# A change to a kernel

A Trainium2 kernel in raw Bass. Each change is traced through the code before it is run; then its result is given, and at the end why.

## The inputs

From the reference program:

~~~python
kernel_name = 'mk_adaln_attn_ffn_d1_seqx_r8_79da38'
~~~

The reference program's inputs, by name, type and shape:

~~~text
x: float32 [8, 128, 512]
itok_Bx16_0_63: int32 [8, 16]
itok_B_207_1644: int32 [8]
itok_B_1_14: int32 [8]
L0_cond_Wq: float32 [4096, 512]
L0_cond_Wk: float32 [1024, 512]
L0_cond_Wv: float32 [1024, 512]
L0_cond_Wo: float32 [512, 4096]
L0_cond_q_norm_w: float32 [128]
L0_cond_k_norm_w: float32 [128]
L0_cond_k_cache: float32 [64, 32, 8, 128]
L0_cond_v_cache: float32 [64, 32, 8, 128]
L0_attn_w_gate: float32 [1376, 512]
L0_attn_w_up: float32 [1376, 512]
L0_attn_w_down: float32 [512, 1376]
L0_cond2_weight: float32 [16, 512, 512]
L0_ffn_packed_w: int32 [131072]
L0_ffn_packed_b: int32 [256]
L0_ffn_scale_w: float32 []
L0_ffn_scale_b: float32 []
~~~

## The kernel

This version passes the check below. Parts that the changes do not touch are left out, as marked.

~~~python
import math
from contextlib import ExitStack
import concourse.bass as bass
from concourse import mybir
F32 = mybir.dt.float32
F32R = mybir.dt.float32r
BF16 = mybir.dt.bfloat16
I32 = mybir.dt.int32
U32 = mybir.dt.uint32
U16 = mybir.dt.uint16
ALU = mybir.AluOpType
ACT = mybir.ActivationFunctionType
P = 128
B, S, DM = 8, 128, 512
D, HQ, HK = 128, 32, 8
# ... lines 16 to 25 left out
STEPS = HK * B
# ... lines 27 to 29 left out
FI = 1376
DROP = FI // 2
FCH = [(i * P, min(P, FI - i * P)) for i in range((FI + P - 1) // P)]
# ... lines 33 to 37 left out
W_PIECES = [(slice(0, 2), slice(0, GQ)), (slice(2, NK), slice(0, GQ)), (slice(0, NK), slice(GQ, GW))]
WO_HALVES = [slice(0, REP // 2), slice(REP // 2, REP)]
ALL_BANKS = range(len(BANKS3))
LAST_BANK = len(BANKS3) - 1
# ... lines 42 to 46 left out
STEP_SIZES = (650.0, 900.0, 1200.0)
# ... lines 48 to 50 left out
ALL_ADDED = STEPS
TAIL = STEPS - 3
WG_FREE = (STEPS - 6, STEPS - 4, STEPS - 3, STEPS - 2)
FIRST = 3
# ... lines 55 to 65 left out
def wait(eng, sem, n):
    if n > 0:
        eng.wait_ge(sem, n)
def at_most(n):
    return min(n, STEPS)
def aligned(at):
    return -(-at // 32) * 32
def product3(pe, out, left, right, start, stop):
    pe.matmul(out, left[0], right[0], start=start, stop=False)
    pe.matmul(out, left[0], right[1], start=False, stop=False)
    return pe.matmul(out, left[1], right[0], start=False, stop=stop)
def adaln_attn_ffn(nc, xt, xn, lens, pages, ids, wqkv, wo, qw, kw, kc, vc, wg, wu, wd, wa, pw, pb, scales,
                   consts, out):
    with ExitStack() as whole:
        def semaphore(name):
            return whole.enter_context(nc.semaphore(name))
# ... lines 82 to 88 stand in the diff
        pages_in = semaphore("pages_in")
# ... lines 90 to 102 left out
        wo_lo_done = [semaphore(f"wo_lo_done{n}") for n in range(2)]
# ... lines 104 to 110 stand in the diff
        mask_done = semaphore("mask_done")
# ... lines 112 to 148 left out
        acc_added = semaphore("acc_added")
# ... lines 150 to 152 left out
        with ExitStack() as phase1:
            sb = tensors(phase1)
            ps = lambda name, n: phase1.enter_context(nc.psum_tensor(name, [P, n], F32))
# ... lines 156 to 224 left out
        wd_in = semaphore("wd_in")
        wa_in = semaphore("wa_in")
        xn_in = semaphore("xn_in")
        out_done = semaphore("out_done")
        wu_hi_done = semaphore("wu_hi_done")
# ... lines 230 to 236 stand in the diff
        upped = semaphore("upped")
        silu_done = semaphore("silu_done")
# ... lines 239 to 252 stand in the diff
        x1_turned = semaphore("x1_turned")
# ... lines 254 to 265 left out
        res_done = semaphore("res_done")
# ... lines 267 to 270 left out
        with ExitStack() as phase2:
            sb = tensors(phase2)
            ps = lambda name, n: phase2.enter_context(nc.psum_tensor(name, [P, n], F32))
            gu_ps = [ps(f"gu_ps{j}", 1536) for j in (1, 0)][::-1]
            turn2_ps, out_ps = ps("turn2_ps", 512), ps("out_ps", 512)
            NF = len(FCH)
            def placed(at):
                def place(name, shape, dt=F32, size=4):
                    here = nc.alloc_sbuf_tensor_at(name, [P, *shape], dt, offset=at[0])
                    at[0] = aligned(at[0] + math.prod(shape) * size)
                    return here
                return place
            def twice(at, name, shape):
                return [nc.alloc_sbuf_tensor_at(name + kind, [P, *shape], dt, offset=at)
                        for kind, dt in (("_raw", F32), ("_lo", F32R))]
            big = NK * FI * 4
            wg_raw, wg_lo = twice(weights_at, "wg", [NK, FI])
            wg_hi = nc.alloc_sbuf_tensor_at("wg_hi", [P, NK, FI], F32R, offset=weights_at + big)
            wu_raw, wu_lo = twice(weights_at + 2 * big, "wu", [NK, FI])
# ... lines 290 to 319 stand in the diff
            assert rest[0] <= small_at
            small = placed([phase1_end])
            scl = small("scl", [2])
            ids_sb = small("ids_sb", [B], I32)[0:1, :]
            sum_m = [small(f"sum_m{j}", [1]) for j in range(2)]
# ... lines 325 to 337 stand in the diff
            was = with_last(wa_sb, "wa", [NK, DM])
            assert last_at[0] <= weights_at + 2 * big
            turn_pss = [turn2_ps[:, :], gu_ps[0][:, 0:512]]
            out_pss = [out_ps[:, :], gu_ps[0][:, 512:1024]]
            HALVES = [slice(0, DM // 2), slice(DM // 2, DM)]
            down_last_ps = [gu_ps[0][:, 512:512 + DM // 2], gu_ps[1][:, 0:DM // 2]]
            turn_last_ps = [gu_ps[0][:, 0:DM // 2], gu_ps[1][:, 512:512 + DM // 2]]
            adapted_last_ps = [gu_ps[0][:, 1024:1024 + DM // 2], gu_ps[1][:, 1024:1024 + DM // 2]]
            def own(i):
# ... lines 347 to 355 stand in the diff
                def _(sp):
# ... lines 357 to 361 left out
                    for n, (ks, cols) in enumerate(W_PIECES):
                        sp.dma_start(w_raw[:, ks, cols], wqkv[0, :, ks, cols]).then_inc(w0_in[n], 16)
# ... lines 364 to 383 left out
                    sp.wait_ge(kv_projected, STEPS - B + 1)
                    sp.dma_start(wg_raw[:, 2:NK, :], wg[:, 2:NK, :]).then_inc(wg_in[1], 16)
                    sp.wait_ge(kv_projected, STEPS)
                    sp.dma_start(wu_raw[:, :, :], wu).then_inc(wu_in, 16)
# ... lines 388 to 398 stand in the diff
                        t = own(b)
# ... lines 400 to 405 left out
                        if not t:
                            wait(sp, res_done, b)
# ... lines 408 to 414 stand in the diff
                @block.gpsimd
                def _(pool):
# ... lines 417 to 421 left out
                    pool.tensor_scalar(idx[:, 0, :], pages_i[:, :], float(PSIZE * HK), cst[:, C_LANE:C_LANE + 1],
                                       ALU.mult, ALU.add).then_inc(idx_ready, 1)
# ... lines 424 to 453 left out
                    def norms(s, b):
                        wait(pool, squares_done, s + 1)
                        pool.tensor_tensor(ss_eps[:, :], ss[:, :], eps[:, :], ALU.add).then_inc(eps_added, 1)
# ... lines 457 to 460 left out
                    def step(s, b, g):
# ... lines 462 to 464 left out
                        if live(s + 3):
# ... lines 466 to 482 stand in the diff
# ... lines 483 to 486 left out
                        pool.tensor_tensor(x1s[t][:, :], x1s[t][:, :], xns[t][:, :], ALU.add).then_inc(x1_done, 1)
                    def add_bias(i):
                        t = own(i)
                        wait(pool, x1_done, i + 1)
                        pool.tensor_tensor(xns[t][:, :], x1s[t][:, :], bias[:, :], ALU.add).then_inc(x1b_done, 1)
# ... lines 492 to 496 left out
                    def add_int4(i):
# ... lines 498 to 512 stand in the diff
# ... lines 513 to 520 left out
                    def signed_weights():
                        lo, hi = slice(0, D // 2), slice(D // 2, D)
# ... lines 523 to 528 left out
                    def table(n, group, part):
# ... lines 530 to 533 left out
                        to = ((qa, qb), (ka, kb))[n][part]
# ... lines 535 to 554 left out
# ... lines 555 to 561 stand in the diff
                    last_tile(B - 1)
                @block.tensor
                def _(pe):
# ... lines 565 to 634 left out
                    def values(s, b, j):
                        if j == 0:
                            wait(pe, v_lo_done, s + 1)
                            if s == 0:
                                wait(pe, kv_copied, FIRST)
                        wait(pe, p_lo_done[j], s + 1)
                        at = (b + j) % 2
# ... lines 642 to 645 left out
                    def project_o(s, b, g):
# ... lines 647 to 653 stand in the diff
                            at = slice(h * P, (h + 1) * P)
                            last = product3(pe, proj_ps[:, :], (ot_hi[:, at], ot_lo[:, at]),
# ... lines 656 to 662 left out
                    def step(s, b, g):
# ... lines 664 to 731 left out
                    def front(i):
# ... lines 733 to 739 stand in the diff
                            last = pe.transpose(front_ps[i][:, k * P:(k + 1) * P], acc[:, i, k * P:(k + 1) * P], ident)
                        last.then_inc(c_turned, 1)
                    def products(j, w, bank, ks):
                        at, n = BANKS3[bank]
# ... lines 744 to 748 left out
                    def gate(i, bank, ks=range(NK)):
                        first, end = (1, 0) if i == 1 else (0, LAST_BANK)
# ... lines 751 to 772 left out
                    def turn_h(i, n):
# ... lines 774 to 813 stand in the diff
# ... lines 814 to 857 left out
                    def turn_y(i):
# ... lines 859 to 865 stand in the diff
# ... lines 866 to 874 left out
                    def second_tile(i):
# ... lines 876 to 878 left out
                        up(i, 2)
                        for n in ALL_JOBS:
                            turn_h(i - 1, n)
                        pe.wait_ge(wd_in, 2 * 16)
                        down(i - 1)
                        gate(i + 1, 1)
                        turn_x1(i - 1)
# ... lines 886 to 970 left out
                def _(act):
# ... lines 972 to 1120 left out
                    def steps_ahead():
# ... lines 1122 to 1154 left out
                        split_x(4)
# ... lines 1156 to 1173 stand in the diff
                        wait(act, h_turned[n], i + 1)
# ... lines 1175 to 1185 stand in the diff
                        wait(act, downed, i + 1)
                        if i == 0:
                            act.wait_ge(unpacked, UNPACKED)
                        act.activation(x1s[t][:, :], out_pss[t], ACT.Copy).then_inc(down_copied, 1)
                    def copy_x1(i):
# ... lines 1191 to 1193 left out
                        act.activation(x1s[t][:, :], turn_pss[t], ACT.Copy).then_inc(x1_copied, 1)
                    def copy_y(i):
# ... lines 1196 to 1202 stand in the diff
                        wait(act, y_turned, i + 1)
                        act.activation(ys[t][:, :], turn_pss[t], ACT.Copy).then_inc(yt_copied, 1)
                        wait(act, yt_copied, i + 1)
                        act.activation(yt_his[t][:, :], ys[t][:, :], ACT.Copy).then_inc(yt_hi_done, 1)
                    def scale_int4(i):
                        t = own(i)
                        wait(act, int4_done, i + 1)
                        act.activation(ys[t][:, :], out_pss[t], ACT.Copy, scale=scl[:, 0:1]).then_inc(int4_scaled, 1)
# ... lines 1211 to 1216 stand in the diff
                        copy_down(i - 1)
                        copy_x1(i - 1)
                        silu(i + 1)
                        magnitudes(i + 1)
                        copy_y(i - 1)
                        if i + 2 < B:
                            front(i + 2)
                    def copy_y_last(half):
                        wait(act, adapted, B + half)
                        at = HALVES[half]
                        act.activation(ys[1][:, at], adapted_last_ps[half], ACT.Copy).then_inc(y_copied, 1)
                    def round_y_last(half):
                        wait(act, y_turned, B + half)
                        at = HALVES[half]
                        act.activation(yt_his[1][:, at], turn_last_ps[half], ACT.Copy).then_inc(yt_hi_done, 1)
# ... lines 1232 to 1248 left out
                    act.activation(warm[:, :], eps[:, 0:1], ACT.Sin)
# ... lines 1250 to 1255 stand in the diff
                    for i in range(1, B - 1):
# ... lines 1257 to 1259 left out
                def _(dve):
# ... lines 1261 to 1265 left out
                    def split_w(g, n):
                        ks, cols = W_PIECES[n]
                        wait(dve, w_hi_done[n], g + 1)
                        dve.tensor_tensor(w_lo[:, ks, cols], w_raw[:, ks, cols], w_hi[:, ks, cols].bitcast(F32),
                                          ALU.subtract).then_inc(w_lo_done[n], 1)
# ... lines 1271 to 1277 left out
                    lo, hi = slice(0, D // 2), slice(D // 2, D)
# ... lines 1279 to 1285 stand in the diff
                        wait(dve, ropeq_done, s)
# ... lines 1287 to 1292 left out
                    def add_q(s, b):
                        wait(dve, ropeq_parts, s + 1)
                        dve.tensor_tensor(rot_q[:, b % 2, :, :], rot_q[:, b % 2, :, :], rot_b[:, 0:REP, :], ALU.add)\
                            .then_inc(ropeq_done, 1)
# ... lines 1297 to 1303 stand in the diff
                        wait(dve, kv_copied, s + 1)
# ... lines 1305 to 1357 left out
                    def split_probs(s, b, j):
                        wait(dve, p_hi_done[j], s + 1)
                        at = (b + j) % 2
# ... lines 1361 to 1366 left out
                    def add_up(s, b):
# ... lines 1368 to 1374 left out
                        added.then_inc(acc_added, 1)
                    def tables(n, group):
# ... lines 1377 to 1382 left out
                        dve.scalar_tensor_tensor(ta[:, bs, lo], cosines[:, bs, :], factor, w_of(lo), ALU.mult, ALU.mult)
# ... lines 1384 to 1390 stand in the diff
                                          ALU.subtract).then_inc(xt_lo_done, 1)
# ... lines 1392 to 1419 left out
                    def step(s, b):
# ... lines 1421 to 1426 left out
                        normalise(s + 1, b1, (1,))
# ... lines 1428 to 1433 stand in the diff
                        split_new_k(s + 2)
# ... lines 1435 to 1440 stand in the diff
# ... lines 1441 to 1532 left out
                    def second_late_step(s, b):
# ... lines 1534 to 1538 left out
                        pick_guess(0, 2)
# ... lines 1540 to 1545 stand in the diff
                    def split_gate(s, slot):
                        piece = WG_LO_AT.get(s, (None, None))[slot]
                        if piece is not None:
                            k, half = piece // 2, piece % 2
                            at = slice(half * (FI // 2), (half + 1) * (FI // 2))
# ... lines 1551 to 1561 left out
                    def then(instruction):
                        picks[0] += 1
                        instruction.then_inc(picked, 1)
# ... lines 1565 to 1599 stand in the diff
                        after()
# ... lines 1601 to 1606 left out
                        after()
# ... lines 1608 to 1618 stand in the diff
                        dve.wait_ge(upped, i + 1)
# ... lines 1620 to 1626 stand in the diff
# ... lines 1627 to 1629 left out
# ... lines 1630 to 1646 stand in the diff
                                after()
                                then(dve.tensor_tensor(found[:, :], found[:, :], taken[:, :], ALU.bitwise_or))
                                if bit:
                                    after()
# ... lines 1651 to 1657 stand in the diff
                            after()
                            then(dve.tensor_tensor_scan(rank, equal, equal, 0.0, ALU.add, ALU.bypass))
                            after()
                            then(dve.scalar_tensor_tensor(equal, rank, room[:, :], equal, ALU.is_gt, ALU.mult))
# ... lines 1662 to 1668 stand in the diff
                        dve.wait_ge(xn_last_in, 16)
                        wait(dve, downed, B + half)
                        dve.tensor_tensor(x1s[1][:, at], down_last_ps[half], xns[1][:, at], ALU.add)\
                            .then_inc(x1_last_done, 1)
                    def copy_x1_last(half):
                        wait(dve, x1_turned, B + half)
                        dve.tensor_copy(x1t_last[:, HALVES[half]], turn_last_ps[half]).then_inc(x1_last_copied, 1)
                    def split_y_last(half):
                        at = HALVES[half]
# ... lines 1678 to 1724 left out
                    for s in range(TAIL + 1):
# ... lines 1726 to 1732 left out
                        else:
                            step(s, b)
# ... lines 1735 to 1747 stand in the diff
# ... lines 1748 to 1783 left out
        wd=np.asarray(L0_attn_w_down).T,
# ... lines 1785 to 1797 left out
~~~

## The check

Each version is built for the chip and then run in the instruction-level simulator with its race detector on. The run must end, and the outputs must be finite and agree with the reference within bounds. A version can fail by a data race, a semaphore race, a deadlock, NaN or inf, wrong values, a read of memory that it has not written, or a refusal by the build. The simulator fills memory that was never written with NaN and refuses most reads of bytes that still belong to an earlier tile.

## Change 1, to the kernel above

~~~diff
--- before.py
+++ after.py
@@ -82,7 +82,9 @@
         def tensors(stack):
             return lambda name, shape, dt=F32: stack.enter_context(nc.sbuf_tensor(name, shape, dt))
         sb = tensors(whole)
+        acc_at = aligned(nc.sbuf_base)
         acc = sb("acc", [P, B, DM])
+        assert nc.sbuf_base == acc_at + B * DM * 4
         cst = sb("cst", [P, C_KEY])
         ident = cst[:, C_ID:C_ID + P]
         const_in = semaphore("const_in")
@@ -104,7 +106,7 @@
         setup_dve = semaphore("setup_dve")
         setup_pool = semaphore("setup_pool")
         sines_done = semaphore("sines_done")
-        tables_done = [semaphore(f"tables_done{n}") for n in range(2)]
+        tables_done = semaphore("tables_done")
         pool_tables_done = [semaphore(f"pool_tables_done{n}") for n in range(2)]
         filled = semaphore("filled")
         signed_done = semaphore("signed_done")
@@ -230,7 +232,6 @@
         wu_lo_done = semaphore("wu_lo_done")
         unpacked = semaphore("unpacked")
         c_turned = semaphore("c_turned")
-        ct_copied = semaphore("ct_copied")
         ct_hi_done = semaphore("ct_hi_done")
         ct_lo_done = semaphore("ct_lo_done")
         gated = semaphore("gated")
@@ -239,14 +240,15 @@
         abs_done = semaphore("abs_done")
         picked = semaphore("picked")
         cleared = semaphore("cleared")
-        flag_done = semaphore("flag_done")
-        flag_turned = semaphore("flag_turned")
         flag_ready = semaphore("flag_ready")
         held_dve = semaphore("held_dve")
         su_done = semaphore("su_done")
         h_done = semaphore("h_done")
         h_turned = [semaphore(f"h_turned{n}") for n in range(3)]
         h_copied = [semaphore(f"h_copied{n}") for n in range(3)]
+        h_lo_done = semaphore("h_lo_done")
+        wd_hi_done = semaphore("wd_hi_done")
+        wd_lo_done = semaphore("wd_lo_done")
         downed = semaphore("downed")
         down_copied = semaphore("down_copied")
         x1_done = semaphore("x1_done")
@@ -290,30 +292,35 @@
             wu_hi = nc.alloc_sbuf_tensor_at("wu_hi", [P, NK, FI], F32R, offset=weights_at + 3 * big)
             rest = [rest_at]
             place = placed(rest)
-            c_sb = place("c_sb", [DM])
             ct_hi, ct_lo = [None, None], [None, None]
             for j in range(2):
                 ct_hi[j] = place(f"ct_hi{j}", [DM], F32R)
                 ct_lo[j] = place(f"ct_lo{j}", [DM], F32R)
             s_sb0 = place("s_sb0", [FI])
-            m_sb0 = place("m_sb0", [FI])
-            junk = place("junk", [FI], BF16, 2)
-            h_sb0 = place("h_sb0", [FI])
+            m_sb = place("m_sb", [FI])
+            w_sb = place("w_sb", [FI])
+            junk = w_sb[:, FI // 2:FI].bitcast(BF16)
+            wd_raw, wd_lo = twice(rest[0], "wd", [NF - 1, DM])
+            rest[0] += (NF - 1) * DM * 4
+            packed_at = rest[0]
+            y = place("y", [DM])
+            x1 = place("x1", [DM])
+            ht_at = rest[0]
+            ht_raw = place("ht_raw", [NF, S])
+            ht_hi = nc.alloc_sbuf_tensor_at("ht_hi", [P, NF, S], F32R, offset=ht_at)
             wf_i = nc.alloc_sbuf_tensor_at("wf_i", [P, 2, 2, DM], I32, offset=rest[0])
             wf = place("wf", [2, 2, DM], F32R)
             bias_i = nc.alloc_sbuf_tensor_at("bias_i", [P, DM // 2, 2], I32, offset=rest[0])
             bias = place("bias", [DM])
-            ht_at = rest[0]
-            ht = place("ht", [NF, S])
-            y = place("y", [DM])
-            x1 = place("x1", [DM])
-            m_sb = [m_sb0, place("m_sb1", [FI])]
+            ht_lo = place("ht_lo", [NF, S], F32R)
             s_sb = [s_sb0, place("s_sb1", [FI])]
             xn_sb = place("xn_sb", [DM])
             wa_sb = place("wa_sb", [NK, DM])
             yt_hi, yt_lo = place("yt_hi", [DM], F32R), place("yt_lo", [DM], F32R)
-            wd_sb = place("wd_sb", [NF, DM])
-            h_sb = [h_sb0, place("h_sb1", [FI])]
+            wd_end_raw, wd_end_lo = twice(rest[0], "wd_end", [1, DM])
+            rest[0] += DM * 4
+            wd_hi_own = place("wd_hi_own", [6, DM], F32R)
+            wd_hi_acc = nc.alloc_sbuf_tensor_at("wd_hi_acc", [P, 5, DM], F32R, offset=acc_at)
             tried, found, taken = (place(n, [1], I32) for n in ("tried", "found", "taken"))
             top, chosen, many_turned = place("top", [TOP]), place("chosen", [TOP]), place("many_turned", [32])
             any_many = place("any_many", [1], I32)
@@ -325,13 +332,21 @@
             edge, count, slope, room, reach = (small(n, [1]) for n in ("edge", "count", "slope", "room", "reach"))
             many = small("many", [32])
             warm = small("warm", [1])
+            WD_PARTS = [slice(4, 8), slice(8, NF - 1), slice(0, 4)]
+            def wd_places(c):
+                if c == NF - 1:
+                    return wd_end_raw[:, 0, :], wd_hi_acc[:, 4, :], wd_end_lo[:, 0, :]
+                return wd_raw[:, c, :], wd_hi_acc[:, c, :] if c < 4 else wd_hi_own[:, c - 4, :], wd_lo[:, c, :]
+            def split_down(i, c):
+                return i >= (1 if c < 4 else 2 if c == NF - 1 else 0)
             HT_JOBS = [FCH[0:4], FCH[4:8], FCH[8:]]
             ALL_JOBS = range(len(HT_JOBS))
             last_at = [weights_at]
             place_last = placed(last_at)
             def with_last(t, name, shape, dt=F32):
                 return [t, place_last(name + "_last", shape, dt)]
-            hts = with_last(ht, "ht", [NF, S])
+            ht_his = with_last(ht_hi, "ht_hi", [NF, S], F32R)
+            ht_los = with_last(ht_lo, "ht_lo", [NF, S], F32R)
             xns, x1s, ys = (with_last(t, n, [DM]) for t, n in ((xn_sb, "xn"), (x1, "x1"), (y, "y")))
             x1t_last = place_last("x1t_last", [DM])
             yt_his, yt_los = (with_last(t, n, [DM], F32R) for t, n in ((yt_hi, "yt_hi"), (yt_lo, "yt_lo")))
@@ -347,9 +362,8 @@
                 return int(i == B - 1)
             def h_ps(i, n):
                 return (out_pss if n == 1 else turn_pss)[own(i)]
-            packed_at = ht_at + NF * S * 4
             pw_sb = nc.alloc_sbuf_tensor_at("pw_sb", [P, 2, DM], I32, offset=packed_at)[:, :, :]
-            pb_sb = ht[:, 0:2, :].rearrange("p c t -> p (c t)").bitcast(I32)
+            pb_sb = ht_raw[:, 0:2, :].rearrange("p c t -> p (c t)").bitcast(I32)
             front_ps = [proj_ps] * 2 + [turn2_ps] * (B - 2)
             with nc.Block() as block:
                 @block.sync
@@ -388,11 +402,11 @@
                     sp.wait_ge(p_turned[NJ - 1], STEPS - 1)
                     sp.dma_start(pw_sb, pw).then_inc(packed_in, 16)
                     sp.dma_start(pb_sb, pb).then_inc(packed_in, 16)
+                    sp.dma_start(wd_raw[:, :, :],
+                                 wd[0:(NF - 1) * P, :].rearrange("(c p) n -> p c n", p=P)).then_inc(wd_in, 16)
                     last = FCH[-1][1]
                     sp.wait_ge(acc_added, ALL_ADDED)
-                    sp.dma_start(wd_sb[:, 0:NF - 1, :],
-                                 wd[0:(NF - 1) * P, :].rearrange("(c p) n -> p c n", p=P)).then_inc(wd_in, 16)
-                    sp.dma_start(wd_sb[0:last, NF - 1, :], wd[(NF - 1) * P:FI, :]).then_inc(wd_in, 16)
+                    sp.dma_start(wd_end_raw[0:last, 0, :], wd[(NF - 1) * P:FI, :]).then_inc(wd_in, 16)
                     sp.wait_ge(scales_in, 2 * 16)
                     for b in range(B):
                         adapter = sp.value_load(ids_sb[:, b:b + 1], min_val=0, max_val=wa.shape[0] - 1)
@@ -408,7 +422,7 @@
                         sp.dma_start(xns[t][:, :], xn[b * S:(b + 1) * S, :]).then_inc(xn_last_in if t else xn_in, 16)
                         if b:
                             sp.wait_ge(res_done, b)
-                            sp.dma_start(out[(b - 1) * S:b * S, :], acc[:, b - 1, :]).then_inc(out_done, 16)
+                            sp.dma_start(out[(b - 1) * S:b * S, :], y[:, :]).then_inc(out_done, 16)
                     sp.wait_ge(res_last_done, 1)
                     sp.dma_start(out[(B - 1) * S:B * S, :], acc[:, B - 1, :]).then_inc(out_done, 16)
                     sp.wait_ge(out_done, B * 16)
@@ -466,17 +480,10 @@
                             gather_k(s + 3, b3, g + (b + 3) // B)
                         if s < 4:
                             table(s // 2, 2, s % 2)
-                        if s == STEPS - 3:
-                            for i in range(2):
-                                front(i)
                         if live(s + 1):
                             split_v(s + 1, b1)
                         if live(s + 3):
                             norms(s + 3, b3)
-                    def front(i):
-                        wait(pool, ct_hi_done, i + 1)
-                        pool.tensor_tensor(ct_lo[i % 2][:, :], c_sb[:, :], ct_hi[i % 2][:, :].bitcast(F32), ALU.subtract)\
-                            .then_inc(ct_lo_done, 1)
                     def add_x(i):
                         t = own(i)
                         wait(pool, down_copied, i + 1)
@@ -498,15 +505,13 @@
                         t = own(i)
                         wait(pool, int4_scaled, i + 1)
                         wait(pool, x1b_done, i + 1)
-                        pool.tensor_tensor(acc[:, i, :], ys[t][:, :], xns[t][:, :], ALU.add).then_inc(res_done, 1)
+                        pool.tensor_tensor(ys[t][:, :], ys[t][:, :], xns[t][:, :], ALU.add).then_inc(res_done, 1)
                     def tile(i):
                         if i > 1:
                             y_lo(i - 2)
                             add_int4(i - 2)
                         add_x(i - 1)
                         add_bias(i - 1)
-                        if i + 2 < B:
-                            front(i + 2)
                     def add_bias_last():
                         wait(pool, x1_last_done, len(HALVES))
                         pool.tensor_tensor(xns[1][:, :], x1s[1][:, :], bias[:, :], ALU.add).then_inc(x1b_done, 1)
@@ -555,7 +560,6 @@
                     for s in range(STEPS):
                         step(s, s % B, s // B)
                     pool.drain()
-                    front(2)
                     pool.wait_ge(unpacked, UNPACKED)
                     for i in range(1, B - 1):
                         tile(i)
@@ -647,7 +651,7 @@
                         wait(pe, kv_copied, at_most(s + 4))
                         wait(pe, o_lo_done, s + 1)
                         if s == TAIL:
-                            wait(pe, ct_copied, 2)
+                            wait(pe, ct_lo_done, 2)
                         for h in range(REP):
                             if b == 0 and h % 2 == 0:
                                 wait(pe, wo_lo_done[h // 2], g + 1)
@@ -733,7 +737,7 @@
                         if i < 2:
                             wait(pe, kv_copied, STEPS)
                             wait(pe, acc_added, TAIL)
-                            wait(pe, ct_copied, i)
+                            wait(pe, ct_lo_done, i)
                         elif i == 2:
                             wait(pe, max_done[REP - 1], STEPS)
                         for k in range(NK):
@@ -774,40 +778,50 @@
                         if n == 0:
                             wait(pe, h_done, i + 1)
                             if i == 0:
-                                wait(pe, ct_copied, 3)
+                                wait(pe, ct_lo_done, 3)
                             elif not own(i):
                                 wait(pe, yt_copied, i)
                         elif n == 1:
                             if not own(i):
                                 wait(pe, int4_scaled, i)
                         else:
-                            wait(pe, h_copied[0], i + 1)
+                            h_ready(i, 0)
                         to = h_ps(i, n)
                         for m, (at, width) in enumerate(HT_JOBS[n]):
-                            last = pe.transpose(to[0:width, m * P:(m + 1) * P], h_sb[i % 2][:, at:at + width], ident)
+                            last = pe.transpose(to[0:width, m * P:(m + 1) * P], s_sb[i % 2][:, at:at + width], ident)
                         last.then_inc(h_turned[n], 1)
+                    def h_ready(i, n):
+                        if n == 0:
+                            wait(pe, h_copied[0], 1)
+                        wait(pe, h_lo_done, 3 * i + n)
+                        if n == 2 and not split_down(i, NF - 1):
+                            wait(pe, h_copied[2], i + 1)
+                    def down_products(i, to, cols):
+                        t = own(i)
+                        for c in range(NF):
+                            width, first, end = FCH[c][1], c == 0, c == NF - 1
+                            raw, hi, lo = (w[0:width, cols] for w in wd_places(c))
+                            if c == 0:
+                                h_ready(i, 0)
+                                h_ready(i, 1)
+                            elif c == 8:
+                                h_ready(i, 2)
+                            if i == 0 and c in (4, 8):
+                                pe.wait_ge(wd_lo_done, 1 if c == 4 else 2)
+                            elif i == 1 and first:
+                                pe.wait_ge(wd_lo_done, 3)
+                            elif i == 2 and end:
+                                pe.wait_ge(wd_lo_done, 4)
+                            if split_down(i, c):
+                                last = product3(pe, to, (ht_his[t][0:width, c, :], ht_los[t][0:width, c, :]), (hi, lo),
+                                                first, end)
+                            else:
+                                last = pe.matmul(to, ht_raw[0:width, c, :], raw, start=first, stop=end)
+                        last.then_inc(downed, 1)
                     def down(i):
-                        for c in range(NF):
-                            width = FCH[c][1]
-                            if c == 0:
-                                wait(pe, h_copied[0], i + 1)
-                                wait(pe, h_copied[1], i + 1)
-                            elif c == 8:
-                                wait(pe, h_copied[2], i + 1)
-                            last = pe.matmul(out_ps[:, :], ht[0:width, c, :], wd_sb[0:width, c, :],
-                                             start=(c == 0), stop=(c == NF - 1))
-                        last.then_inc(downed, 1)
+                        down_products(i, out_ps[:, :], slice(0, DM))
                     def down_last(half):
-                        for c in range(NF):
-                            width = FCH[c][1]
-                            if c == 0:
-                                wait(pe, h_copied[0], B)
-                                wait(pe, h_copied[1], B)
-                            elif c == 8:
-                                wait(pe, h_copied[2], B)
-                            last = pe.matmul(down_last_ps[half], hts[1][0:width, c, :],
-                                             wd_sb[0:width, c, HALVES[half]], start=(c == 0), stop=(c == NF - 1))
-                        last.then_inc(downed, 1)
+                        down_products(B - 1, down_last_ps[half], HALVES[half])
                     def turn_x1_last(half):
                         wait(pe, x1_last_done, half + 1)
                         for r in range(2):
@@ -859,7 +873,7 @@
                         t = own(i)
                         wait(pe, y_copied, i + 1)
                         if i + 3 < B:
-                            wait(pe, ct_copied, i + 4)
+                            wait(pe, ct_lo_done, i + 4)
                         split = ys[t][:, :].rearrange("p (a q r) -> p a r q", a=2, r=2)
                         for c in range(NK):
                             last = pe.transpose(turn_pss[t][:, c * P:(c + 1) * P], split[:, c // 2, c % 2, :], ident)
@@ -1156,18 +1170,31 @@
                         hide_keys(3)
                     def front(i):
                         wait(act, c_turned, i + 1)
-                        wait(act, ct_lo_done, i)
-                        act.activation(c_sb[:, :], front_ps[i][:, :], ACT.Copy).then_inc(ct_copied, 1)
-                        wait(act, ct_copied, i + 1)
-                        act.activation(ct_hi[i % 2][:, :], c_sb[:, :], ACT.Copy).then_inc(ct_hi_done, 1)
+                        act.activation(ct_hi[i % 2][:, :], front_ps[i][:, :], ACT.Copy).then_inc(ct_hi_done, 1)
                     def silu(i):
                         wait(act, gated, i + 1)
-                        wait(act, h_done, i - 1)
+                        wait(act, h_turned[2], i - 1)
                         act.activation(s_sb[i % 2][:, :], gu_ps[i % 2][:, 0:FI], ACT.Silu).then_inc(silu_done, 1)
                     def magnitudes(i):
                         wait(act, silu_done, i + 1)
-                        act.activation(m_sb[i % 2][:, :], s_sb[i % 2][:, :], ACT.Abs, accum_out=sum_m[i % 2][:, :])\
+                        wait(act, h_done, i)
+                        act.activation(m_sb[:, :], s_sb[i % 2][:, :], ACT.Abs, accum_out=sum_m[i % 2][:, :])\
                             .then_inc(abs_done, 1)
+                    def split_wd(n):
+                        act.wait_ge(wd_in, 16)
+                        act.wait_ge(acc_added, ALL_ADDED)
+                        at = WD_PARTS[n]
+                        if n == 2:
+                            act.wait_ge(c_turned, 4)
+                            to = wd_hi_acc[:, 0:4, :]
+                        else:
+                            to = wd_hi_own[:, at.start - 4:at.stop - 4, :]
+                        act.activation(to, wd_raw[:, at, :], ACT.Copy).then_inc(wd_hi_done, 1)
+                    def split_wd_end():
+                        raw, hi, _ = (w[0:FCH[-1][1], :] for w in wd_places(NF - 1))
+                        act.wait_ge(wd_in, 2 * 16)
+                        act.wait_ge(c_turned, 5)
+                        act.activation(hi, raw, ACT.Copy).then_inc(wd_hi_done, 1)
                     def copy_h(i, n):
                         t = own(i)
                         job, c, to = HT_JOBS[n], 4 * n, h_ps(i, n)
@@ -1175,11 +1202,14 @@
                         if i == 0:
                             act.wait_ge(unpacked, BIAS_READ)
                         full = sum(width == P for _, width in job)
-                        last = act.activation(hts[t][:, c:c + full, :].rearrange("p c t -> p (c t)"),
+                        into = ht_his[t] if split_down(i, c) else ht_raw
+                        last = act.activation(into[:, c:c + full, :].rearrange("p c t -> p (c t)"),
                                               to[:, 0:full * P], ACT.Copy)
-                        for m in range(full, len(job)):
-                            width = job[m][1]
-                            last = act.activation(hts[t][0:width, c + m, :], to[0:width, m * P:(m + 1) * P], ACT.Copy)
+                        if full < len(job):
+                            width = job[full][1]
+                            into = ht_his[t] if split_down(i, c + full) else ht_raw
+                            last = act.activation(into[0:width, c + full, :], to[0:width, full * P:(full + 1) * P],
+                                                  ACT.Copy)
                         last.then_inc(h_copied[n], 1)
                     def copy_down(i):
                         t = own(i)
@@ -1196,7 +1226,7 @@
                         t = own(i)
                         wait(act, adapted, i + 1)
                         if not t:
-                            wait(act, res_done, i)
+                            wait(act, out_done, i * 16)
                         act.activation(ys[t][:, :], out_pss[t], ACT.Copy).then_inc(y_copied, 1)
                     def split_y(i):
                         t = own(i)
@@ -1211,6 +1241,10 @@
                     def tile(i):
                         if i > 1:
                             split_y(i - 2)
+                            if i == 2:
+                                split_wd(2)
+                            if i == 3:
+                                split_wd_end()
                             scale_int4(i - 2)
                         for n in ALL_JOBS:
                             copy_h(i - 1, n)
@@ -1250,6 +1284,8 @@
                     steps_ahead()
                     for s in range(STEPS):
                         step(s, s % B, s // B)
+                    split_wd(1)
+                    split_wd(0)
                     silu(1)
                     magnitudes(1)
                     act.wait_ge(scales_in, 2 * 16)
@@ -1279,7 +1315,7 @@
                     def rotate_q(s, b):
                         if s < B:
                             if s < 2 * FIRST:
-                                dve.wait_ge(tables_done[0], s // FIRST + 1)
+                                dve.wait_ge(tables_done, 1 if s < FIRST else 3)
                             else:
                                 dve.wait_ge(pool_tables_done[0], 2)
                         wait(dve, q_copied, s + 1)
@@ -1297,7 +1333,7 @@
                     def rotate_k(s, b):
                         if s < B:
                             if s < FIRST:
-                                dve.wait_ge(tables_done[1], 1)
+                                dve.wait_ge(tables_done, 2)
                             else:
                                 dve.wait_ge(pool_tables_done[1], s // FIRST * 2)
                         wait(dve, kn_turned, s)
@@ -1384,7 +1420,7 @@
                         dve.scalar_tensor_tensor(ta[:, bs, hi], cosines[:, bs, :], factor, w_of(hi), ALU.mult, ALU.mult)
                         dve.scalar_tensor_tensor(tb[:, bs, lo], sines[:, bs, :], -factor, w_of(hi), ALU.mult, ALU.mult)
                         dve.scalar_tensor_tensor(tb[:, bs, hi], sines[:, bs, :], factor, w_of(lo), ALU.mult, ALU.mult)\
-                            .then_inc(tables_done[n], 1)
+                            .then_inc(tables_done, 1)
                     def split_x(b):
                         dve.wait_ge(xt_hi_done, b + 1)
                         dve.tensor_tensor(xt_lo[:, b, :, :], x_raw[:, b, :, :], xt_hi[:, b, :, :].bitcast(F32),
@@ -1428,6 +1464,8 @@
                         split_probs(s, b, 4)
                         normalise(s + 1, b1, (2,))
                         split_gate(s, 0)
+                        if s == TAIL:
+                            split_c(0)
                         split_cached_k(s + 2)
                         normalise(s + 1, b1, (3,))
                         split_q(s + 2)
@@ -1435,6 +1473,8 @@
                         if live(s + 3):
                             rotate_q(s + 3, b3)
                         split_o(s)
+                        if s == TAIL:
+                            split_c(1)
                         maxima(s + 2, b2, (0, 1))
                         split_probs(s + 1, b1, 0)
                         if live(s + 3):
@@ -1540,6 +1580,7 @@
                         split_probs(s, b, 4)
                         unpack(0)
                         split_o(s)
+                        split_c(2)
                         times_up(0)
                         pick_near(0)
                         add_up(s, b)
@@ -1565,35 +1606,84 @@
                     def after():
                         if picks[0]:
                             dve.wait_ge(picked, picks[0])
-                    def below(m, threshold):
-                        return dve.tensor_scalar(junk[:, :], m[:, :], threshold, None, ALU.is_lt, ALU.add,
+                    def below(threshold):
+                        return dve.tensor_scalar(junk, m_sb[:, :], threshold, None, ALU.is_lt, ALU.add,
                                                  accum_out=count[:, :])
+                    def split_c(i):
+                        wait(dve, ct_hi_done, i + 1)
+                        dve.tensor_tensor(ct_lo[i % 2][:, :], front_ps[i][:, :], ct_hi[i % 2][:, :].bitcast(F32),
+                                          ALU.subtract).then_inc(ct_lo_done, 1)
+                    def split_h(i, n):
+                        t = own(i)
+                        job, c, to = HT_JOBS[n], 4 * n, h_ps(i, n)
+                        dve.wait_ge(h_copied[n], i + 1)
+                        full = sum(width == P for _, width in job)
+                        last = dve.tensor_tensor(ht_los[t][:, c:c + full, :].rearrange("p c t -> p (c t)"),
+                                                 to[:, 0:full * P],
+                                                 ht_his[t][:, c:c + full, :].rearrange("p c t -> p (c t)").bitcast(F32),
+                                                 ALU.subtract)
+                        if full < len(job) and split_down(i, c + full):
+                            width = job[full][1]
+                            last = dve.tensor_tensor(ht_los[t][0:width, c + full, :],
+                                                     to[0:width, full * P:(full + 1) * P],
+                                                     ht_his[t][0:width, c + full, :].bitcast(F32), ALU.subtract)
+                        last.then_inc(h_lo_done, 1)
+                    def split_wd(n):
+                        at = WD_PARTS[n]
+                        dve.wait_ge(wd_hi_done, (2, 1, 3)[n])
+                        if n == 2:
+                            dve.wait_ge(downed, 1)
+                            hi = wd_hi_acc[:, 0:4, :]
+                        else:
+                            hi = wd_hi_own[:, at.start - 4:at.stop - 4, :]
+                        dve.tensor_tensor(wd_lo[:, at, :], wd_raw[:, at, :], hi.bitcast(F32), ALU.subtract)\
+                            .then_inc(wd_lo_done, 1)
+                    def split_wd_end():
+                        raw, hi, lo = (w[0:FCH[-1][1], :] for w in wd_places(NF - 1))
+                        dve.wait_ge(wd_hi_done, 4)
+                        dve.wait_ge(downed, 2)
+                        dve.tensor_tensor(lo, raw, hi.bitcast(F32), ALU.subtract).then_inc(wd_lo_done, 1)
                     def pick(i):
-                        for guess in range(len(STEP_SIZES)):
-                            pick_guess(i, guess)
+                        pick_guess(i, 0)
+                        if i >= 2 and i + 1 < B:
+                            split_c(i + 1)
+                        pick_guess(i, 1)
+                        pick_guess(i, 2)
+                        if i == 2:
+                            split_h(1, 0)
+                            split_wd(2)
+                            split_h(1, 1)
+                            split_h(1, 2)
+                        if i == 3:
+                            split_wd_end()
                         pick_near(i)
+                        if i > 2:
+                            split_h(i - 1, 0)
                         pick_edge(i)
+                        if i > 2:
+                            split_h(i - 1, 1)
+                            split_h(i - 1, 2)
                     def pick_guess(i, guess):
-                        m, step = m_sb[i % 2], STEP_SIZES[guess]
+                        step = STEP_SIZES[guess]
                         if guess == 0:
                             dve.wait_ge(abs_done, i + 1)
-                            wait(dve, h_turned[2], i - 1)
                             wait(dve, h_done, i)
                             after()
                             then(dve.tensor_scalar(edge[:, :], sum_m[i % 2][:, :], MEDIAN_OF_MEAN / FI, None, ALU.mult))
                         after()
                         then(dve.tensor_scalar(slope[:, :], edge[:, :], -1.0 / step, None, ALU.mult))
-                        then(below(m, edge[:, :]))
+                        then(below(edge[:, :]))
                         after()
                         then(dve.scalar_tensor_tensor(edge[:, :], count[:, :], -(step + DROP + AIM), slope[:, :],
                                                       ALU.add, ALU.mult))
                     def pick_near(i):
-                        m, w = m_sb[i % 2], h_sb[i % 2]
                         after()
-                        then(below(m, edge[:, :]))
-                        then(dve.scalar_tensor_tensor(w[:, :], m[:, :], edge[:, :], m[:, :], ALU.is_lt, ALU.mult))
+                        then(below(edge[:, :]))
+                        after()
+                        then(dve.scalar_tensor_tensor(w_sb[:, :], m_sb[:, :], edge[:, :], m_sb[:, :],
+                                                      ALU.is_lt, ALU.mult))
                     def pick_edge(i):
-                        w = h_sb[i % 2]
+                        w = w_sb
                         after()
                         then(dve.tensor_scalar(room[:, :], count[:, :], 0.5 - DROP, None, ALU.add))
                         then(dve.max(top[:, 0:8], w[:, :]))
@@ -1608,11 +1698,11 @@
                         then(dve.tensor_scalar(chosen[:, 0:TOP - 1], top[:, 0:TOP - 1], edge[:, :], None,
                                                ALU.is_gt, ALU.add, accum_out=reach[:, :]))
                         after()
-                        dve.scalar_tensor_tensor(many[:, 0:1], reach[:, :], 0.5, room[:, :],
-                                                 ALU.add, ALU.not_equal).then_inc(flag_done, 1)
-                        dve.wait_ge(flag_done, i + 1)
-                        dve.transpose(many_turned[:, :], many[:, :]).then_inc(flag_turned, 1)
-                        dve.wait_ge(flag_turned, i + 1)
+                        then(dve.scalar_tensor_tensor(many[:, 0:1], reach[:, :], 0.5, room[:, :],
+                                                      ALU.add, ALU.not_equal))
+                        after()
+                        then(dve.transpose(many_turned[:, :], many[:, :]))
+                        after()
                         dve.tensor_reduce(any_many[:, :], many_turned[:, :], mybir.AxisListType.X, ALU.max)\
                             .then_inc(flag_ready, 1)
                     def times_up(i):
@@ -1620,7 +1710,7 @@
                         dve.tensor_tensor(s_sb[i % 2][:, :], gu_ps[i % 2][:, 0:FI], s_sb[i % 2][:, :], ALU.mult)\
                             .then_inc(su_done, 1)
                     def drop_lower_half(i):
-                        m, su, h = m_sb[i % 2], s_sb[i % 2], h_sb[i % 2]
+                        m, su = m_sb, s_sb[i % 2]
                         dve.wait_ge(flag_ready, i + 1)
                         dve.sem_inc(held_dve, 1)
                         blocks = [dve.value_load(any_many[q:q + 1, 0:1], min_val=0, max_val=1)
@@ -1630,17 +1720,17 @@
                         start = picks[0]
                         with dve.If(blocks[0] + blocks[1] + blocks[2] + blocks[3] < 1):
                             dve.sem_inc(picked, GENERAL_LINKS)
-                            dve.scalar_tensor_tensor(h[:, :], m[:, :], edge[:, :], su[:, :], ALU.is_gt, ALU.mult)\
+                            dve.scalar_tensor_tensor(su[:, :], m[:, :], edge[:, :], su[:, :], ALU.is_gt, ALU.mult)\
                                 .then_inc(h_done, 1)
                         with dve.Else():
-                            equal, rank, kept = (h[:, 0:FI // 2].bitcast(BF16), h[:, FI // 2:FI].bitcast(U16),
-                                                 junk[:, :])
+                            equal, rank, kept = (w_sb[:, 0:FI // 2].bitcast(BF16), w_sb[:, FI // 2:FI].bitcast(U16),
+                                                 junk)
                             found_f = found[:, :].bitcast(F32)
                             dve.memset(found[:, :], 0)
                             then(dve.memset(tried[:, :], 1 << 30))
                             for bit in range(30, -1, -1):
                                 after()
-                                then(below(m, tried[:, :].bitcast(F32)))
+                                then(below(tried[:, :].bitcast(F32)))
                                 after()
                                 then(dve.tensor_scalar(taken[:, :], count[:, :], DROP - 0.5, 2.0 ** bit,
                                                        ALU.is_lt, ALU.mult))
@@ -1651,7 +1741,7 @@
                                     then(dve.tensor_scalar(tried[:, :], found[:, :], 1 << (bit - 1), None,
                                                            ALU.bitwise_or))
                             after()
-                            then(below(m, found_f))
+                            then(below(found_f))
                             after()
                             then(dve.tensor_scalar(room[:, :], count[:, :], -1.0, float(DROP), ALU.mult, ALU.add))
                             then(dve.tensor_scalar(equal, m[:, :], found_f, None, ALU.is_equal))
@@ -1662,7 +1752,7 @@
                             after()
                             then(dve.scalar_tensor_tensor(kept, m[:, :], found_f, equal, ALU.is_gt, ALU.max))
                             after()
-                            dve.tensor_tensor(h[:, :], kept, su[:, :], ALU.mult).then_inc(h_done, 1)
+                            dve.tensor_tensor(su[:, :], kept, su[:, :], ALU.mult).then_inc(h_done, 1)
                         assert picks[0] == start + GENERAL_LINKS
                     def add_x_last(half):
                         at = HALVES[half]
@@ -1735,13 +1825,21 @@
                     first_late_step(TAIL + 1, B - 2)
                     second_late_step(TAIL + 2, B - 1)
                     pick_edge(0)
+                    split_wd(1)
                     drop_lower_half(0)
+                    split_wd(0)
+                    split_h(0, 1)
+                    split_h(0, 2)
                     unpack(1)
                     unpack_bias()
                     for i in range(1, B):
                         pick(i)
                         times_up(i)
+                        if i == 1:
+                            split_c(3)
                         drop_lower_half(i)
+                    for n in ALL_JOBS:
+                        split_h(B - 1, n)
                     for half in range(2):
                         add_x_last(half)
                         copy_x1_last(half)
~~~

### Trace

1. Hunks in order:
   - `acc_at` and an assert pin `acc`'s address.
   - `tables_done` becomes one semaphore.
   - `ct_copied`, `flag_done` and `flag_turned` go. `h_lo_done`, `wd_hi_done` and `wd_lo_done` are added.
   - Phase 2 layout: `c_sb`, `h_sb` and the second `m_sb` go. `w_sb`, `ht_raw/hi/lo`, `wd_raw/lo`, `wd_end`, `wd_hi_own` and `wd_hi_acc` (over `acc`) come. `junk` lies in `w_sb`.
   - `WD_PARTS`, `wd_places`, `split_down`, and the `ht_his`/`ht_los` lists.
   - SP: the `wd` load moves before `acc_added`; output is stored from `y`.
   - Pool: `front` is removed; `add_int4` writes `ys`.
   - PE: waits move from `ct_copied` to `ct_lo_done`; `turn_h` reads `s_sb`; `h_ready` and `down_products` are new.
   - ACT: `front` is one copy to `ct_hi`; new waits in `silu` and `magnitudes`; `split_wd`, `split_wd_end`; `copy_h` destinations change; `copy_y` waits `out_done`.
   - DVE: merged table waits; `split_c`, `split_h`, `split_wd`, `split_wd_end`; `pick`, `pick_near`, `pick_edge` and `drop_lower_half` edited; the main loop calls `split_c(3)` at `i == 1`.

2. Table counts. Before, `tables_done[0]` reached 2 and `tables_done[1]` reached 1, three in all. Now `rotate_q` waits 1 or 3 and `rotate_k` waits 2. That suits the order q, k, q. The calls to `tables` are left out, so the order is not confirmed, but producer and reader are both DVE and the top value 3 is reachable.

3. Does `down(0)` read `wd_lo[4:8]` too early? DVE runs `split_wd(1)` (chunks 8 to 9 or so, `wd_lo_done` 1) and later `split_wd(0)` (chunks 4 to 7, value 2). PE waits only 1 at `c == 4`. However, at `c == 0` PE calls `h_ready(0, 1)`, which waits `h_lo_done >= 1`, and that increment comes from `split_h(0, 1)`, issued after `split_wd(0)` on DVE. The Trainium skill calls VectorE's queue strict FIFO. So by then part 0 has been written, and the weak-looking wait is covered.

4. `h_lo_done` arithmetic. For tile 0, `split_h(0,1)` gives 1 and `split_h(0,2)` gives 2; PE waits 0, 1, 2. For tile 1 the values are 3, 4, 5 and PE waits `3 * 1 + n` = 3, 4, 5. For tile 7 they are 21, 22, 23. These agree. `turn_h(i, 2)` overwrites `turn2_ps` only after `h_ready(i, 0)`, and `down` overwrites `out_ps` only after `h_ready(i, 1)`, so the DVE reads of those banks are ordered.

5. `wd_hi_done`: ACT order is parts 1, 0, 2, end, giving 1, 2, 3, 4. DVE waits `(2, 1, 3)[n]` and 4. Agreed.

6. `split_c(i)` waits `ct_hi_done >= i + 1`, which only ACT's `front(i)` raises. Calls on DVE: 0 and 1 at `s == TAIL`, 2 in `second_late_step`, 3 in the main loop at `i == 1`, and in `pick(i)` with `if i >= 2 and i + 1 < B: split_c(i + 1)`. At `i = 2` that is again `split_c(3)`. So index 3 is traced at two places. A double increment would put `ct_lo_done` one ahead from there on. Which trip comes first is the next question.

7. Can the call at `i == 1` ever be met? DVE order for that trip:
   - `pick(1)`
   - `times_up(1)`
   - `split_c(3)`: `wait(dve, ct_hi_done, 4)`
   - `drop_lower_half(1)`: raises `h_done` from 1 to 2

   ACT's order in `tile(1)`, as printed, is `copy_h(0, n)`, `copy_down(0)`, `copy_x1(0)`, `silu(2)`, `magnitudes(2)`, `copy_y(0)`, then `if i + 2 < B: front(i + 2)`, that is `front(3)`.

   The changed `magnitudes(i)` has `wait(act, h_done, i)`, so `magnitudes(2)` waits `h_done >= 2`. That wait exists because `m_sb` is now one buffer, read by `drop_lower_half(1)`.

8. Close the loop with numbers. `ct_hi_done` is 3 after `front(0)`, `front(1)` and `front(2)`. The fourth increment is `front(3)`, behind `magnitudes(2)` on ACT's queue. `magnitudes(2)` needs `h_done` = 2, and the only increments of `h_done` are in `drop_lower_half`: trip 0 gives 1, trip 1 gives 2. Trip 1 stands behind `split_c(3)` on DVE's queue. DVE waits for ACT and ACT waits for DVE.

9. Does another line break it? ACT's prologue for this part has `split_wd(1)`, `split_wd(0)`, `silu(1)`, `magnitudes(1)`. `front(3)` is issued by `tile(1)`; a second, earlier issue would need another printed `front` call past index 2, and the loop's `front(i + 2)` starting at 3 already covers 3 to 7. Both branches of the `If` raise `h_done` only once reached. The wait helper skips only `n <= 0`; here n is 4 and 2. Pool no longer takes any part in this chain. Nothing printed opens the cycle.

10. Does the run get that far? `drop_lower_half(0)` needs `split_wd(1)`, which needs ACT's `split_wd(1)`, which needs `wd_in` 16 and `acc_added` at `ALL_ADDED`. The load's wait is `p_turned`, before `acc_added`, and the last `add_up` stands in `second_late_step` before `pick_edge(0)`. No earlier cycle shows. `magnitudes(1)` waits `h_done` 1, raised by trip 0. So trip 1 is reached.

11. Remaining places. `split_wd(2)` on ACT writes `wd_hi_acc` over `acc` chunks 0 to 3 after `c_turned` 4, when the fronts of tiles 0 to 3 have read them; chunk 4 is written after `c_turned` 5. `copy_y` waits `out_done` `i * 16`, guarding the single `y` against the store. `silu(i)` waits `h_turned[2]` at `i - 1`, covering the reuse of `s_sb`.

12. Weighing: the cycle of steps 7 and 8 is fixed by queue order and data-independent waits, so it holds on every schedule. The doubled `split_c(3)` of step 6 comes later and is never reached. The forecast is a hang, with DVE in `split_c(3)` and ACT in `magnitudes(2)`.

Verdict before the run: it deadlocks (chance of passing: 4 in 100).

### Result

The version failed with a semaphore race.

~~~text
SemaphoreRace: SP (I-193) increments semaphore 205:wd_in from 16 to 32 and is not ordered after Activation (I-15927)'s wait for it >= 16, which can be met by SP (I-191) (incremented it to 16) and also by this update: on hardware the wait may pass after either.
~~~

## Trying a fix

SP's I-191 is the main `wd` load, which brings `wd_in` to 16, and I-193 is the `wd_end_raw` load, which brings it to 32. Change 1 adds ACT waits for 16 in `split_wd`. SP waits only for `acc_added` between the loads, so the second DMA's increments follow neither ACT's wait nor the first load's landing, and early ones can stand in for missing ones. The older waits for `2 * 16` count both loads. SP must see `wd_in` at 16 before issuing the second load, which orders its increments after the counted ones without a new semaphore. Behind this stands the cycle of steps 7 and 8: `split_c(3)` at `i == 1` precedes the `h_done` that `magnitudes(2)` needs. `pick(2)` already makes that call, so the early duplicate goes too.

~~~diff
--- before.py
+++ after.py
@@ -407,4 +407,5 @@
                     last = FCH[-1][1]
                     sp.wait_ge(acc_added, ALL_ADDED)
+                    sp.wait_ge(wd_in, 16)
                     sp.dma_start(wd_end_raw[0:last, 0, :], wd[(NF - 1) * P:FI, :]).then_inc(wd_in, 16)
                     sp.wait_ge(scales_in, 2 * 16)
@@ -1836,6 +1837,4 @@
                         pick(i)
                         times_up(i)
-                        if i == 1:
-                            split_c(3)
                         drop_lower_half(i)
                     for n in ALL_JOBS:
~~~

The first load is issued before SP's new wait, so that wait can end, and the second load's increments then follow it. `pick(2)` calls `split_c(3)` after `h_done` 2 and `abs_done` 3, both already needed before ACT's `front(3)`, so the cycle opens; `ct_lo_done` rises once per tile, to 8. The risk is a further fault in later tiles, likely in left-out waits on the reused buffers or the early `wd` load. Chance of passing: 66 in 100.

The patched version passed the check.

The run confirms that the two edits together pass the check; the patched version was not run on a chip. The new wait on SP cures the race. It gives up overlap between the two `wd` loads, and SP's later loads wait too; a semaphore for the last chunk alone would avoid that. The removal of `split_c(3)` was not tested alone. Of the printed `2 * 16` waits on `wd_in`, only `pe.wait_ge(wd_in, 2 * 16)` is older; the one in `split_wd_end` is new.

## Why change 1 failed

What decides the case is a rule of the race check: on a semaphore that two DMAs raise, an increment that a wait did not count is safe only when it is ordered after that wait or after the increments that the wait counted. The Trainium skill's DMA page agrees: engines finish independently, so two in-flight DMAs sharing a semaphore can fill the count before the earlier one has landed. A chip could therefore copy stale `wd_raw` into `wd_hi_own`; not run.

Before the change, the printed wait on PE asked for the total of both loads, which no mixture can meet early.

The trace in hindsight. Step 10 went wrong. It says ACT's `split_wd(1)` "needs `wd_in` 16" and checks only that the value is reachable. It did not count the other `.then_inc(wd_in, 16)` a few lines below or ask what orders it. Step 1 noted that the load moved, but no step asked which loads a count of 16 stands for. The new wait of 16 beside the retained `2 * 16` showed it.

The cycle of steps 7 and 8 holds in the printed lines, but no run reported it: the race is met earlier, likely at the first `split_wd(1)` after ACT's step loop. The patched version opens the cycle by dropping the call at `i == 1`, which also ends the doubled `split_c(3)` of step 6. Step 12 forecast the hang as the result only because the race had been missed.

To carry over. When a change adds a wait for a partial count on a semaphore that two DMAs raise, check that the second DMA is ordered after that wait or after the first DMA's completion; a wait for the total does not protect a wait for the first part.
